# A change to a kernel

A Trainium2 kernel in raw Bass. Each change is traced through the code before it is run; then its result is given, and at the end why.

## The inputs

From the reference program:

~~~python
kernel_name = 'mk_gnn_ffn_d2_gnn_r8_5fb8da'
~~~

The reference program's inputs, by name, type and shape:

~~~text
x: float32 [6250, 256]
src: int32 [100000]
dst: int32 [100000]
L0_gnn_weight: float32 [256, 256]
L0_gnn_attn_l: float32 [4, 64]
L0_gnn_attn_r: float32 [4, 64]
L0_ffn_router_w1: float32 [256, 128]
L0_ffn_router_b1: float32 [128]
L0_ffn_router_w2: float32 [128, 6]
L0_ffn_router_b2: float32 [6]
L0_ffn_expert_w1: float32 [6, 256, 256]
L0_ffn_expert_b1: float32 [6, 256]
L0_ffn_expert_w2: float32 [6, 256, 256]
L0_ffn_expert_b2: float32 [6, 256]
L0_ffn_expert_w3: float32 [6, 256, 256]
L0_ffn_expert_b3: float32 [6, 256]
L1_gnn_W: float32 [256, 256]
L1_gnn_att_src: float32 [4, 64]
L1_gnn_att_dst: float32 [4, 64]
L1_gnn_bias: float32 [256]
L1_ffn_Wg: float32 [256, 8]
L1_ffn_bg: float32 [8]
L1_ffn_W1: float32 [8, 256, 1024]
L1_ffn_b1: float32 [8, 1024]
L1_ffn_W2: float32 [8, 1024, 256]
L1_ffn_b2: float32 [8, 256]
~~~

## The kernel

This version passes the check below. Parts that the changes do not touch are left out, as marked.

~~~python
import concourse.bass as bass
from concourse import mybir
from contextlib import ExitStack
F32 = mybir.dt.float32
I32 = mybir.dt.int32
F32R = mybir.dt.float32r
BF16 = mybir.dt.bfloat16
ALU = mybir.AluOpType
ACT = mybir.ActivationFunctionType
AX = mybir.AxisListType
P = 128
NODES, DIM = 6250, 256
EDGES = 100000
HEADS, CH = 4, 64
TILES = -(-NODES // P)
TAIL = NODES - (TILES - 1) * P
BODY = 7
TRIPS = TILES // BODY
assert TRIPS * BODY == TILES
KC = DIM // P
EPS = 1e-5
MT = 256
SUB = MT // P
E0, H0, R0 = 6, 256, 128
E1, H1 = 8, 1024
TO, WHICH, SHARE = DIM, DIM + 1, DIM + 3
WIDE0, WIDE1 = DIM + 1, DIM + 5
NODEROWS = TILES * P
MAXT = -(-NODES // MT)
CAP = (MAXT + 1) * MT
NT = (2 * NODES) // MT + E1 + 2
# ... lines 32 to 38 stand in the diff
EROWS = 125
ECOLS = EDGES // EROWS
GPR = ECOLS // GRAN
SEG = SE // GRAN
MAXSTEPS = -(-NGRAN // SEG)
HUGE = 1.0e30
class Shared:
    pass
def lift(eng, sems):
    for s in sems:
        eng.sem_inc(s, 1)
def freed(eng, sem, n):
    eng.wait_ge(sem, n + 1)
class Chain:
    def __init__(self, eng, sem, base=0):
        self.eng, self.sem, self.base, self.n = eng, sem, base, 0
    def mark(self, ins):
        self.n += 1
        ins.then_inc(self.sem, 1)
    def settle(self):
        self.eng.wait_ge(self.sem, self.base + self.n)
    def link(self, ins):
        self.mark(ins)
        self.settle()
def gnn_moe(nc, out, x, src, dst, L0_gnn_weight, L0_gnn_attn_l, L0_gnn_attn_r, L0_ffn_router_w1, L0_ffn_router_b1, L0_ffn_router_w2, L0_ffn_router_b2, L0_ffn_expert_w1, L0_ffn_expert_b1, L0_ffn_expert_w2, L0_ffn_expert_b2, L0_ffn_expert_w3, L0_ffn_expert_b3, L1_gnn_W, L1_gnn_att_src, L1_gnn_att_dst, L1_gnn_bias, L1_ffn_Wg, L1_ffn_bg, L1_ffn_W1, L1_ffn_b1, L1_ffn_W2, L1_ffn_b2):
    with ExitStack() as whole:
        K = Shared()
        K.nc = nc
        def tools(stack, tag):
            def sb(name, shape, dt=F32):
                return stack.enter_context(nc.sbuf_tensor(f"{tag}_{name}", shape, dt))
            def pb(name, shape, dt=F32):
                return stack.enter_context(nc.psum_tensor(f"{tag}_{name}", shape, dt))
            used = []
            bank = K.banks[K.phase % 2]
            K.phase += 1
            K.last_used, K.used = K.used, used
            def sem(name, software=False):
                if software:
                    return whole.enter_context(nc.semaphore(f"{tag}_{name}"))
                if len(used) == len(bank):
                    bank.append(whole.enter_context(nc.semaphore(f"phase{(K.phase - 1) % 2}_{len(bank)}")))
                used.append(bank[len(used)])
                return used[-1]
# ... lines 83 to 86 left out
        K.banks, K.phase, K.used = ([], []), 0, []
        K.clear_last = clear_last
        K.tools = tools
        sb, pb, sem = tools(whole, "g")
        def dram(name, shape, dt=F32):
            return nc.dram_tensor(name, shape, dt, kind="Internal").ap()
        K.T0 = dram("xt_ar", [TILES * P, DIM + 4])
        K.AL = dram("al", [TILES * P, 4])
        K.T1 = dram("h_as", [TILES * P, DIM + 4])
        K.XS = {tag: dram(f"slot_rows_{tag}", [DUMP + 2 * P, wide]) for tag, wide in (("e0", WIDE0), ("e1", WIDE1))}
        K.out = out
        K.YS = dram("expert_out", [2 * NODEROWS + 2 * MT, DIM])
        K.SRCP = dram("src_padded", [EDGES + SE], I32)
        K.DSTP = dram("dst_padded", [EDGES + SE])
        K.GR = dram("granule_range", [2, NGRAN])
        K.RT = dram("tile_range", [TILES, 2])
        K.X = sb("x", [P, TILES, DIM])
        K.ident = sb("ident", [P, P])
        K.iota = sb("iota", [P, 512])
        K.pid = sb("pid", [P, 1])
        K.valid = sb("valid", [P, 1])
        K.valids = sb("valids", [P, TILES, 1])
        K.dump = sb("dump", [P, TILES, 2])
        K.vneg = sb("vneg", [P, 1])
        K.eps = sb("eps", [P, 1])
        K.tri = sb("tri", [P, P], BF16)
        K.ones = sb("ones", [P, P], BF16)
        K.onesf = sb("onesf", [P, max(TILES, NT)])
        K.POS = sb("slot_of", [P, TILES, 2], I32)
        K.TE = sb("slot_tiles", [P, NT, 3], I32)
        K.WT = sb("weight_of", [P, TILES, 2])
        K.PADS = sb("pads", [P, E1], I32)
        K.LAST = sb("last_pair", [P, 1], I32)
        K.ET = sb("edge_steps", [1, TILES, 3], I32)
        K.AD = sb("as_ad", [P, TILES, 8])
        K.dstI = sb("dst_first", [P, TILES], I32)
        K.srcI = sb("src_first", [P, TILES], I32)
        K.rawA = sb("raw_first", [P, KC * H1])
        K.rawL = sb("raw_last", [P, (H1 // P) * DIM])
        K.BA = sb("bias_hidden", [P, E1 * (H1 // P)])
        K.BL = sb("bias_last", [P, E1, DIM])
        K.weights = {"e0": Weights(K, "e0", sem, E0, H0, (L0_ffn_expert_w1, L0_ffn_expert_b1), (L0_ffn_expert_w3, L0_ffn_expert_b3),
                                   (L0_ffn_expert_w2, L0_ffn_expert_b2)),
                     "e1": Weights(K, "e1", sem, E1, H1, (L1_ffn_W1, L1_ffn_b1), (L1_ffn_W2, L1_ffn_b2))}
        K.w0 = sb("project_first", [P, KC, DIM + 8])
        K.att0 = sb("attend_first", [P, 2, DIM])
        K.w0_in = sem("project_first_in", software=True)
        K.x_in = [sem(f"x_in{b}", software=True) for b in range(2)]
        K.index_in = sem("index_in", software=True)
        K.x, K.src, K.dst = x, src, dst
# ... lines 137 to 142 left out
        experts(K, "e0", E0, H0, ACT.Relu, True)
# ... lines 144 to 162 left out
def setup(K, src, dst, first):
    nc = K.nc
    with ExitStack() as stack:
        sb, pb, sem = K.tools(stack, "s")
        vdump = sb("vdump", [P, 2])
        zero = sb("zero", [P, DIM])
        dload = sb("dload", [EROWS, ECOLS], I32)
        dflt = sb("dflt", [EROWS, ECOLS])
        rng = sb("rng", [EROWS, 2, GPR])
        padf = sb("padf", [P, SE // P])
        padi = sb("padi", [P, SE // P], I32)
        made = sem("made")
        dst_in = sem("dst_in")
        ready = sem("ready")
        stored = sem("stored")
        with nc.Block() as block:
# ... lines 179 to 193 left out
            def _(v):
# ... lines 195 to 213 left out
                v.wait_ge(dst_in, 16)
# ... lines 215 to 220 left out
            def _(sp):
                sp.dma_start(dload[:, :], dst.rearrange("(p e) -> p e", p=EROWS)).then_inc(dst_in, 16)
# ... lines 223 to 225 left out
            def _(act):
                act.dma_start(K.SRCP[0:EDGES].rearrange("(p e) -> p e", p=EROWS),
                              src.rearrange("(p e) -> p e", p=EROWS)).then_inc(stored, 16)
                act.wait_ge(ready, 6)
                act.dma_start(K.SRCP[EDGES:EDGES + SE].rearrange("(p e) -> p e", p=P), padi[:, :]).then_inc(stored, 16)
                act.dma_start(K.DSTP[EDGES:EDGES + SE].rearrange("(p e) -> p e", p=P), padf[:, :]).then_inc(stored, 16)
# ... lines 232 to 235 left out
                act.dma_start(K.DSTP[0:EDGES].rearrange("(p e) -> p e", p=EROWS), dflt[:, :]).then_inc(stored, 16)
# ... lines 237 to 240 left out
class EdgeRanges:
    def __init__(self, K, sb, sem):
        self.K = K
        self.idx = sb("idx", [TILES, NGRAN])
# ... lines 245 to 257 left out
        K = self.K
        sp.dma_start(self.lo[:, :], K.GR[0:1, :].rearrange("o g -> (o g)").partition_broadcast(TILES)).then_inc(self.ranges_in, 16)
        sp.dma_start(self.hi[:, :], K.GR[1:2, :].rearrange("o g -> (o g)").partition_broadcast(TILES)).then_inc(self.ranges_in, 16)
    def number(self, gp):
        self.K.nc.gpsimd.iota(self.idx[:, :], pattern=[[1, NGRAN]], base=0, channel_multiplier=0,
                              allow_small_or_imprecise_dtypes=True).then_inc(self.index_made, 1)
    def turn(self, sp):
        K = self.K
# ... lines 266 to 269 left out
    def spans(self, v):
        nc, K = self.K.nc, self.K
        lo, hi, idx, first, last, span, cnt, cmp = self.lo, self.hi, self.idx, self.first, self.last, self.span, self.cnt, self.cmp
# ... lines 273 to 280 left out
        ch.link(nc.vector.tensor_tensor(lo[:, :], lo[:, :], idx[:, :], ALU.add))
        ch.link(nc.vector.scalar_tensor_tensor(hi[:, :], idx[:, :], 1.0, hi[:, :], ALU.add, ALU.mult))
# ... lines 283 to 291 left out
        nc, K = self.K.nc, self.K
# ... lines 293 to 299 left out
def project(K, tag, pre, gat_weights=None, router=None, gate=None):
    nc = K.nc
    with ExitStack() as stack:
        sb, pb, sem = K.tools(stack, tag)
# ... lines 304 to 317 left out
        else:
            bias = sb("bias", [P, NC])
            E = NC
            wide = WIDE0 if router else WIDE1
            XS = K.XS["e0" if router else "e1"]
# ... lines 323 to 336 left out
            before = sb("before", [P, E], BF16)
# ... lines 338 to 381 left out
        passed = sem("passed")
# ... lines 383 to 398 left out
        lifts = (rows_used, o_ready, pT_ready, y_kept, pO_ready, yT_ready, rh_ready, og_free)
# ... lines 400 to 413 left out
        def tables(ch):
# ... lines 415 to 417 left out
            v.sem_inc(count_in, 1)
# ... lines 419 to 425 left out
            ch.link(V.tensor_tensor(cmp[:, :, :], cnt[:, :].rearrange("p (e o) -> p e o", o=1).to_broadcast([P, E, MAXT]),
                                    kt[:, :].rearrange("p (o k) -> p o k", o=1).to_broadcast([P, E, MAXT]), ALU.is_gt))
# ... lines 428 to 433 left out
            ch.link(V.tensor_tensor(cj[:, :, :], end[:, :].rearrange("p (o e) -> p o e", o=1).to_broadcast([P, NT, E]),
                                    K.iota[:, 0:NT].rearrange("p (j o) -> p j o", o=1).to_broadcast([P, NT, E]), ALU.is_le))
# ... lines 436 to 439 left out
            ch.link(V.tensor_tensor(cj[:, :, :], cj[:, :, :], skip[:, :].rearrange("p (o e) -> p o e", o=1).to_broadcast([P, NT, E]), ALU.mult))
# ... lines 441 to 461 left out
        def tiles(t, n):
            return slice(t, t + n) if isinstance(t, int) else bass.ds(t, n)
        with nc.Block() as block:
            @block.sync
            def _(sp):
# ... lines 467 to 484 left out
                if pre == "load":
                    K.weights["e0"].load_biases(sp)
# ... lines 487 to 493 left out
                if routed:
                    if gate:
                        with sp.Fori(0, TRIPS - 1) as i:
                            r0 = sp.snap(i * (BODY * P))
                            freed(sp, y_kept, i * BODY + BODY)
                            sp.sem_inc(passed, 1)
                            sp.dma_start(K.out[bass.ds(r0, BODY * P), :].rearrange("(t p) c -> p t c", p=P),
                                         K.X[:, bass.ds(i * BODY, BODY), :]).then_inc(stored, 16)
                            sp.wait_ge(stored, sp.snap(i * 16 + 16))
                            sp.sem_inc(passed, 1)
# ... lines 504 to 511 left out
                    for e, r0 in enumerate([*ends, E * CAP]):
                        at = slice(r0, r0 + MT) if e == E else bass.ds(r0, MT)
                        sp.dma_start(XS[at, :].rearrange("(s p) d -> p s d", p=P), pad[:, e % 2, :, :]).then_inc(padded, 16)
                    sp.wait_ge(padded, 16 * (E + 1))
                def store(i):
                    r0, half = i * (BODY * P), (i % 2) * BODY
                    if not isinstance(i, int):
                        r0, half = sp.snap(r0), sp.snap(half)
                        rows, part = bass.ds(r0, BODY * P), bass.ds(half, BODY)
                    else:
                        rows, part = slice(r0, r0 + BODY * P), slice(half, half + BODY)
                    n_st = (i + 1) * (32 if pre == "load" else 16)
                    if not isinstance(i, int):
                        n_st = sp.snap(n_st)
# ... lines 526 to 529 left out
                    else:
                        sp.dma_start(K.T1[rows, :].rearrange("(t p) c -> p t c", p=P), og[:, part, 0:DIM + 4]).then_inc(stored, 16)
                    sp.wait_ge(stored, n_st)
                    sp.sem_inc(passed, 1)
                def free(i):
                    sp.wait_ge(o_ready, i * BODY + (BODY + 2) if isinstance(i, int) else sp.snap(i * BODY + (BODY + 2)))
                    sp.sem_inc(og_free, 1)
                if pre == "load":
                    with sp.Fori(0, TRIPS) as i:
                        store(i)
                        with sp.If(i < TRIPS - 1):
# ... lines 541 to 552 left out
            def _(gp):
                lift(gp, lifts)
# ... lines 555 to 559 left out
                def gather(i):
                    for j in range(BODY):
                        t = i * BODY + j
                        freed(gp, rows_used, max(0, t - BODY + 1))
                        gp.indirect_dma_start(rows[:, j, :], None, K.T0,
                                              bass.IndirectOffsetOnAxis(ap=K.dstI[:, t:t + 1], axis=0)).then_inc(gathered[j], 16)
                        gp.indirect_dma_start(left[:, j, :], None, K.AL,
                                              bass.IndirectOffsetOnAxis(ap=K.srcI[:, t:t + 1], axis=0)).then_inc(gathered[j], 16)
                def scatter(i, k):
# ... lines 569 to 572 left out
                    for t in range(i * BODY, (i + 1) * BODY):
                        gp.indirect_dma_start(XS, bass.IndirectOffsetOnAxis(ap=K.POS[:, t, k:k + 1], axis=0),
                                              Y[:, t, :], None).then_inc(sent[k], 16)
                if pre == "load":
# ... lines 577 to 579 left out
                    K.weights["e0"].load_first(gp)
# ... lines 581 to 597 left out
            def _(v):
                if gat_weights:
                    ch = Chain(v, w_ready)
                    v.wait_ge(w_in, 16 * n_w)
                    for k in range(KC):
                        ch.link(nc.vector.tensor_tensor(prod[:, :, :], att[:, :, :],
                                                        w[:, k:k + 1, 0:DIM].to_broadcast([P, 2, DIM]), ALU.mult))
                        ch.link(nc.vector.tensor_reduce(w[:, k, DIM:DIM + 8],
                                                        prod[:, :, :].rearrange("p n (h c) -> p (n h) c", h=HEADS),
# ... lines 607 to 620 left out
                def update(i):
# ... lines 622 to 626 left out
                    if pre == "attn0":
# ... lines 628 to 632 left out
                        nc.vector.tensor_tensor(z[:, :, :], z[:, :, :], z1[:, :, :].to_broadcast([P, BODY, 4]),
# ... lines 634 to 637 left out
                        ch.link(nc.vector.tensor_tensor(z[:, :, :], z[:, :, :], z1[:, :, :].to_broadcast([P, BODY, 4]), ALU.mult))
                        for j in range(BODY):
                            ch.mark(nc.vector.tensor_tensor(
                                mix[:, j, :].rearrange("p (h c) -> p h c", h=HEADS),
                                rows[:, j, 0:DIM].rearrange("p (h c) -> p h c", h=HEADS),
                                z[:, j, :].rearrange("p (h o) -> p h o", o=1).to_broadcast([P, HEADS, CH]), ALU.mult))
                        ch.settle()
                        for j in range(BODY):
                            ch.mark(nc.vector.tensor_reduce(
                                tmp[:, j, :].rearrange("p (c o) -> p c o", o=1),
                                mix[:, j, :].rearrange("p (h c) -> p c h", h=HEADS), AX.X, ALU.add))
                        ch.settle()
                        for j in range(BODY):
                            Xt = K.X[:, tiles(t0 + j, 1), :].rearrange("p o (h c) -> p (o h) c", h=HEADS)
                            nc.vector.tensor_tensor(Xt, Xt, tmp[:, j:j + 1, :].to_broadcast([P, HEADS, CH]),
                                                    ALU.add).then_inc(rows_used, 1)
                        freed(v, rows_used, i * BODY + BODY)
                        v.sem_inc(passed, 1)
                    if pre == "combine":
# ... lines 657 to 662 left out
                        for j in range(BODY):
                            last = V.scalar_tensor_tensor(K.X[:, t0 + j, :], rows[:, b, 1, j, :], K.WT[:, t0 + j, 1:2], K.X[:, t0 + j, :], ALU.mult, ALU.add)
# ... lines 665 to 669 left out
                    v.sem_inc(passed, 1)
# ... lines 671 to 686 left out
                def place(i):
# ... lines 688 to 691 left out
                    V.tensor_tensor(lg[:, :, :], pO[0][:, 0:BODY * E].rearrange("p (t e) -> p t e", e=E),
                                    bias[:, :].rearrange("p (o e) -> p o e", o=1).to_broadcast([P, BODY, E]), ALU.add).then_inc(o_ready, 1)
                    freed(v, o_ready, i + 1)
                    te = [P, BODY, E]
                    def of_expert(ap):
                        return ap[:, :].rearrange("p (o e) -> p o e", o=1).to_broadcast(te)
                    val = lg
                    if router:
                        ch.link(V.tensor_reduce(r[:, :, :], lg[:, :, :], AX.X, ALU.max))
                        V.tensor_tensor(p[:, :, :], lg[:, :, :], r[:, :, :].to_broadcast(te), ALU.subtract).then_inc(exp_in, 1)
# ... lines 702 to 704 left out
                        ch.link(V.tensor_tensor(p[:, :, :], p[:, :, :], r[:, :, :].to_broadcast(te), ALU.mult))
                        val = p
                    for k in range(2):
                        best = top[:, :, k:k + 1] if gate else K.WT[:, tiles(t0, BODY), k:k + 1]
                        ch.link(V.tensor_reduce(best, val[:, :, :], AX.X, ALU.max))
                        ch.link(V.tensor_tensor(c[0][:, :, :], val[:, :, :], best.to_broadcast(te), ALU.is_equal))
# ... lines 711 to 714 left out
                        ch.link(V.tensor_tensor(M[k][:, :, :], c[0][:, :, :], r[:, :, :].to_broadcast(te), ALU.is_equal))
# ... lines 716 to 719 left out
                    for k in range(2):
                        ch.mark(V.tensor_tensor(M[k][:, :, :], M[k][:, :, :], K.valids[:, tiles(t0, BODY), :].to_broadcast(te), ALU.mult))
# ... lines 722 to 742 left out
                    if router and (not isinstance(i, int) or i > 0):
# ... lines 744 to 749 left out
                def trip(i):
                    if not isinstance(i, int) or i + 1 < TRIPS:
                        norm(i + 1)
                    if routed:
                        place(i)
                    if not isinstance(i, int) or i + 2 < TRIPS:
# ... lines 756 to 763 left out
                else:
                    with v.Fori(1, TRIPS - 3) as i:
# ... lines 766 to 776 left out
            def _(act):
# ... lines 778 to 787 left out
                with act.Fori(0, TRIPS) as i:
                    t0 = i * BODY
                    half = act.snap((i % 2) * BODY) if gat_weights else None
                    def take(j):
                        if gat_weights:
                            if j == 0:
                                with act.If(i > 1):
                                    act.wait_ge(og_free, i)
                                    act.sem_inc(passed, 1)
                            freed(act, pO_ready, i * BODY + j + 1)
                            if pre != "load":
                                nc.scalar.activation(K.AD[:, bass.ds(t0 + j, 1), :].rearrange("p o d -> p (o d)"),
                                                     pO[j % 2][:, DIM:DIM + 8], ACT.Copy)
                            nc.scalar.activation(og[:, bass.ds(half + j, 1), :].rearrange("p o d -> p (o d)"), pO[j % 2][:, 0:NC], ACT.Copy).then_inc(o_ready, 1)
# ... lines 802 to 805 left out
                    for j in range(BODY):
                        freed(act, pT_ready, i * BODY + j + 1)
                        nc.scalar.activation(yT[:, j, :, :].rearrange("p k m -> p (k m)"), pT[j % 2][:, 0:KC * P],
                                             ACT.Copy).then_inc(yT_ready, 1)
                        if not gat_weights:
                            nc.scalar.activation(Y[:, bass.ds(t0 + j, 1), 0:DIM].rearrange("p o d -> p (o d)"), yg[:, j, :],
                                                 ACT.Copy).then_inc(y_kept, 1)
# ... lines 813 to 817 left out
                        if gate and j == BODY - 3:
                            with act.If(i > 0):
                                shares(i)
                        if j == BODY - 2:
                            with act.If(i < TRIPS - 1):
# ... lines 823 to 835 left out
            def _(pe):
# ... lines 837 to 864 left out
                def count(i):
                    pe.wait_ge(masks, i + 1)
                    nc.tensor.matmul(pr[:, 0:BODY * E], K.tri[:, :], Mb[:, :, :].rearrange("p t e -> p (t e)"), start=True, stop=False)
                    for j in range(BODY - 1):
                        n = BODY - 1 - j
                        nc.tensor.matmul(pr[:, (j + 1) * E:BODY * E].rearrange("p (t e) -> p t e", e=E), K.ones[:, :],
                                         Mb[:, j:j + 1, :].to_broadcast([P, n, E]), start=False, stop=False)
                    nc.tensor.matmul(pr[:, 0:BODY * E].rearrange("p (t e) -> p t e", e=E), K.ones[:, :],
                                     before[:, :].rearrange("p (o e) -> p o e", o=1).to_broadcast([P, BODY, E]),
                                     start=False, stop=True).then_inc(ranks, 1)
                def trip(i):
                    for j in range(BODY + 2):
# ... lines 877 to 882 left out
                        if routed and j == 2 and not isinstance(i, int):
# ... lines 884 to 889 left out
                with pe.Fori(1, TRIPS) as i:
# ... lines 891 to 896 left out
class Weights:
    def __init__(self, K, tag, sem, E, H, first, last, middle=None):
        HC = H // P
# ... lines 900 to 916 left out
    def load(self, gp, k, e):
        w, rows = self.of[k]
        if isinstance(e, int):
            at = slice(e * rows, (e + 1) * rows)
        else:
            row = self.nc.s_assert_within(gp.snap(e * rows), 0, w.shape[0] - rows, skip_runtime_bounds_check_because=
                                          "an expert's successor is loaded only where there is one")
            at = bass.ds(row, rows)
        gp.dma_start(self.raw[k], w[at, :].rearrange("(k p) h -> p k h", p=P)).then_inc(self.loaded[k], 16)
# ... lines 926 to 934 left out
def experts(K, tag, E, H, func, deep):
    nc = K.nc
    HC = H // P
# ... lines 938 to 941 left out
    with ExitStack() as stack:
        sb, pb, sem = K.tools(stack, tag)
# ... lines 944 to 951 left out
        to_all = sb("to_all", [P, NT, SUB], I32)
# ... lines 953 to 955 left out
        to = [sb(f"to{b}", [P, SUB], I32) for b in range(2)]
# ... lines 957 to 980 left out
        passed = sem("passed")
# ... lines 982 to 986 left out
        def field(eng, t, c, top):
            at = slice(t, t + 1) if isinstance(t, int) else bass.ds(t, 1)
            return eng.value_load(K.TE[0:1, at, c:c + 1].rearrange("o a b -> o (a b)"), min_val=0, max_val=top)
        def expert(eng, t):
            return field(eng, t, 0, E - 1)
        def begins(eng, t):
            return eng.If(field(eng, t, 2, 1) > 0)
# ... lines 994 to 1001 left out
        with nc.Block() as block:
            @block.gpsimd
            def _(gp):
                lift(gp, (wl_split, ob_free, ob_free))
                def landed(n):
                    for s in range(SUB):
                        gp.wait_ge(sent[s], n * 16)
                    gp.sem_inc(passed, 1)
                def scatter(t, b):
                    for s in range(SUB):
# ... lines 1012 to 1014 left out
                        gp.sem_inc(passed, 1)
                        at = bass.IndirectOffsetOnAxis(ap=to[b][:, s:s + 1], axis=0)
                        if deep:
                            gp.indirect_dma_start(K.YS, at, ob[b][:, s, :], None).then_inc(sent[s], 16)
                        else:
                            gp.indirect_dma_start(K.out, at, ob[b][:, s, :], None, bounds_check=NODES - 1, oob_is_err=False,
                                                  compute_op=ALU.add).then_inc(sent[s], 16)
                def next_first(e):
                    freed(gp, wa_split, (e + 1) * NP)
                    gp.sem_inc(passed, 1)
                    with gp.If(e < E - 1):
                        W.load(gp, "a", e + 1)
                def next_middle(e):
                    freed(gp, wm_split, e + 1)
                    gp.sem_inc(passed, 1)
                    with gp.If(e < E - 1):
                        W.load(gp, "m", e + 1)
                def split_last(e):
                    gp.wait_ge(W.loaded["l"], e * 16 + 16)
                    gp.sem_inc(passed, 1)
# ... lines 1035 to 1038 left out
                def next_last(e):
                    freed(gp, wl_split, (e + 1) * NP)
                    gp.sem_inc(passed, 1)
                    with gp.If(e < E - 1):
                        W.load(gp, "l", e + 1)
                def trip(i, b):
                    t = i * 2 + b
                    freed(gp, tile_done, t + 1)
                    gp.sem_inc(passed, 1)
# ... lines 1048 to 1058 left out
                    if b == 0:
                        with gp.If(i > 0):
                            landed(t)
                            gp.sem_inc(ob_free, 1)
                    else:
                        landed(t)
                        gp.sem_inc(ob_free, 1)
# ... lines 1066 to 1075 left out
                with gp.Fori(0, gp.snap(last + 1)) as i:
                    trip(i, 0)
                    trip(i, 1)
                landed(last * 2 + 2)
            @block.sync
            def _(sp):
                def rows(i, b):
                    t = i * 2 + b
                    r0 = field(sp, t, 1, BLANK)
                    if not isinstance(i, int) or i > 0:
                        freed(sp, to_ready, t - 1)
                    sp.dma_start(xs[b][:, :, :], XS[bass.ds(r0, MT), :].rearrange("(s p) d -> p s d", p=P)).then_inc(x_in[b], 16)
# ... lines 1088 to 1090 left out
                with sp.Fori(1, sp.snap(last + 1)) as i:
# ... lines 1092 to 1097 left out
            def _(pe):
# ... lines 1099 to 1102 left out
                def turn(t, q, b):
                    pe.wait_ge(x_in[b], q * 16 + 16)
                    if not isinstance(t, int) or t >= 2:
# ... lines 1106 to 1160 left out
                with pe.Fori(0, last) as i:
# ... lines 1162 to 1166 left out
            def _(act):
                def highs(w, t, before, done):
                    e = 0 if isinstance(t, int) and t == 0 else expert(act, t)
                    act.wait_ge(W.loaded[w], e * 16 + 16)
                    raw, to, signal = (rawA, WA[0], wa_high) if w == "a" else (rawM, WM[0], wm_high)
                    if not isinstance(t, int) or t > 0:
                        freed(act, done, t * HC)
                    act.sem_inc(passed, 1)
                    for p in range(NP):
                        nc.scalar.activation(columns(to, p), columns(raw, p), ACT.Copy).then_inc(signal, 1)
                def units(t, b, to, bias, base, ready, h_done, l_done, used):
                    e = expert(act, t)
                    freed(act, *used)
                    for u in range(HC):
                        freed(act, ready, t * HC + (u + 1))
                        slot_free(act, l_done, t * HC + u)
                        at = bias[:, bass.ds(e * HC + u, 1)]
                        n = base + u % RING
                        nc.scalar.activation(full[n][:, :], pH[n][:, 0:MT], func, bias=at)
                        nc.scalar.activation(to[b][0][:, u, :], pH[n][:, 0:MT], func, bias=at).then_inc(h_done, 1)
                def x_highs(t, b):
                    freed(act, pX_ready, t + 1)
                    if not isinstance(t, int) or t >= 2:
                        freed(act, f_ready, (t - 1) * HC)
                    nc.scalar.activation(xT[b][0][:, :, :], pX[b][:, :, :], ACT.Copy).then_inc(x_high, 1)
                def scale(t):
                    at = slice(t, t + 1) if isinstance(t, int) else bass.ds(t, 1)
# ... lines 1194 to 1196 left out
                    for s in range(SUB):
                        nc.scalar.activation(scaled[:, s, :], pO[s][:, 0:DIM], ACT.Copy,
                                             scale=share[:, at, s:s + 1].rearrange("p o s -> p (o s)")).then_inc(scaled_ready, 1)
                def trip(i, b, begin, between, end):
# ... lines 1201 to 1203 left out
                    if begin:
                        t = r + D
                        used = (tile_done, t - 1) if not deep else (m_ready, (t - 1) * HC)
                        if isinstance(t, int):
# ... lines 1208 to 1212 left out
                    if between:
                        t = r + 1
                        used = (tile_done, 0) if isinstance(t, int) else (tile_done, t - 1)
# ... lines 1216 to 1221 left out
                act.sem_inc(fh_ready, RING)
                act.sem_inc(mh_ready, RING)
# ... lines 1224 to 1233 left out
                with act.Fori(0, last) as i:
# ... lines 1235 to 1239 left out
            def _(v):
# ... lines 1241 to 1244 left out
                def lows(w, t):
                    e = 0 if isinstance(t, int) and t == 0 else expert(v, t)
# ... lines 1247 to 1254 left out
                def shares(t, b):
                    at = slice(t, t + 1) if isinstance(t, int) else bass.ds(t, 1)
                    freed(v, pX_ready, t + 1)
                    if deep:
                        V.tensor_copy(to_all[:, at, :].rearrange("p o s -> p (o s)"), xs[b][:, :, TO]).then_inc(to_ready, 1)
# ... lines 1260 to 1262 left out
                    V.scalar_tensor_tensor(picked[:, :, :], xs[b][:, :, WHICH:WHICH + 2], K.iota[:, bass.ds(e, 1)], xs[b][:, :, SHARE:SHARE + 2],
                                           ALU.is_equal, ALU.mult).then_inc(picked_ready, 1)
                    v.wait_ge(picked_ready, t + 1)
                    V.tensor_reduce(share[:, at, :].rearrange("p o s -> p (o s)").rearrange("p (s o) -> p s o", o=1),
                                    picked[:, :, :], AX.X, ALU.add).then_inc(share_ready, 1)
                    V.tensor_copy(to_all[:, at, :].rearrange("p o s -> p (o s)"), xs[b][:, :, TO]).then_inc(to_ready, 1)
                def o_out(t, b):
# ... lines 1270 to 1272 left out
                    V.tensor_copy(to[b][:, :], to_all[:, bass.ds(t, 1), :].rearrange("p o s -> p (o s)"))
                    if deep:
                        freed(v, tile_done, t + 1)
                    for s in range(SUB):
                        if deep:
                            V.tensor_tensor(ob[b][:, s, :], pO[s][:, 0:DIM], W.bias["l"][:, bass.ds(e, 1), :].rearrange("p o d -> p (o d)"),
# ... lines 1279 to 1281 left out
                        V.scalar_tensor_tensor(ob[b][:, s, :], W.bias["l"][:, bass.ds(e, 1), :].rearrange("p o d -> p (o d)"),
                                               share[:, bass.ds(t, 1), s:s + 1].rearrange("p o s -> p (o s)"), scaled[:, s, :],
# ... lines 1284 to 1302 left out
                v.sem_inc(fl_ready, RING)
                v.sem_inc(ml_ready, RING)
# ... lines 1305 to 1313 left out
                    trip(-1, 0, True, False, False)
                trip(-1, 1, True, deep, False)
                with v.Fori(0, last) as i:
                    trip(i, 0, True, deep, True)
                    trip(i, 1, True, deep, True)
                trip(last, 0, False if deep else "last", deep, True)
                trip(last, 1, False, False, True)
def attention(K, bias_in):
    nc = K.nc
    J = range(len(CHUNKS))
    with ExitStack() as stack:
        sb, pb, sem = K.tools(stack, "at")
        gm = sb("gm", [P, HEADS])
        gt = sb("gt", [P, HEADS])
        adm = sb("adm", [P, TILES, 8])
        exs = sb("exs", [P, TILES, HEADS])
        pm = sem("pm")
        gm_ready = sem("gm_ready")
        gm_all = sem("gm_all")
        self_z = sem("self_z")
        with nc.Block() as block:
            @block.vector
            def _(v):
                V = nc.vector
                ch = Chain(v, pm)
                AS, ADs = K.AD[:, :, 0:4], K.AD[:, :, 4:8]
                ch.mark(V.tensor_reduce(gm[:, :].rearrange("p (h o) -> p h o", o=1),
                                        K.AD[:, 0:TILES - 1, 0:4].rearrange("p t h -> p h t"), AX.X, ALU.max))
                ch.link(V.tensor_scalar(gt[:, :], K.AD[:, TILES - 1, 0:4], K.vneg[:, 0:1], None, ALU.add))
                V.tensor_tensor(gm[:, :], gm[:, :], gt[:, :], ALU.max).then_inc(gm_ready, 1)
                v.wait_ge(gm_all, 1)
                ch.link(V.tensor_copy(adm[:, :, 0:4], ADs))
                ch.link(V.tensor_tensor(adm[:, :, 4:8], ADs, gt[:, :].rearrange("p (o h) -> p o h", o=1).to_broadcast([P, TILES, HEADS]), ALU.add))
                ch.link(V.scalar_tensor_tensor(adm[:, :, 4:8], adm[:, :, 4:8], 0.2, adm[:, :, 4:8], ALU.mult, ALU.max))
                ch.link(V.tensor_tensor(exs[:, :, :], AS, ADs, ALU.add))
                ch.link(V.scalar_tensor_tensor(exs[:, :, :], exs[:, :, :], 0.2, exs[:, :, :], ALU.mult, ALU.max))
                ch.link(V.tensor_tensor(exs[:, :, :], exs[:, :, :], adm[:, :, 4:8], ALU.subtract))
                V.tensor_scalar(exs[:, :, :], exs[:, :, :], 0.0, None, ALU.min).then_inc(self_z, 1)
            @block.gpsimd
            def _(gp):
                gp.wait_ge(gm_ready, 1)
                nc.gpsimd.partition_all_reduce(gt[:, :], gm[:, :], P, bass.bass_isa.ReduceOp.max).then_inc(gm_all, 1)
            @block.scalar
            def _(act):
# ... lines 1358 to 1369 stand in the diff
        res = sb("res", [P, DIM])
        rec = sb("rec", [P, HEADS])
        pAd = [pb(f"pAd{j}", [P, 512]) for j in J]
        pAgg = pb("pAgg", [P, 512])
        pIds = pb("pIds", [P, 512])
        TI = pIds[:, 0:P]
        pEx = [pIds[:, P + j * 64:P + (j + 1) * 64] for j in J]
# ... lines 1377 to 1384 stand in the diff
        own_in = sem("own_in")
        own_used = sem("own_used")
        cur_ready = sem("cur_ready")
        ad_ready = sem("ad_ready")
        scored = [sem(f"scored{j}") for j in J]
        ex_ready = sem("ex_ready")
        msg_ready = sem("msg_ready")
        acc_done = sem("acc_done")
        turned = sem("turned")
        ot_ready = sem("ot_ready")
# ... lines 1395 to 1401 stand in the diff
            n = eng.value_load(K.ET[0:1, at, 1:2].rearrange("o a b -> o (a b)"), min_val=1, max_val=MAXSTEPS)
            s0 = eng.value_load(K.ET[0:1, at, 2:3].rearrange("o a b -> o (a b)"), min_val=0, max_val=TILES * MAXSTEPS)
            return n, s0
        with nc.Block() as block:
            @block.sync
            def _(sp):
                sp.dma_start(bias[:, :], bias_in.partition_broadcast(P)).then_inc(bias_ld, 16)
                with sp.Fori(0, TILES) as t:
# ... lines 1410 to 1428 stand in the diff
                lift(gp, lifts)
# ... lines 1430 to 1436 stand in the diff
                            gp.indirect_dma_start(G[j][:, c, :], None, K.T1,
                                                  bass.IndirectOffsetOnAxis(ap=idx[j][:, c:c + 1], axis=0)).then_inc(gathered[j], 16)
            @block.vector
            def _(v):
# ... lines 1441 to 1449 stand in the diff
                    c = CHUNKS[j]
                    v.wait_ge(gathered[j], s * (16 * c) + 16 * c)
                    v.wait_ge(ad_ready, s * NJ + j + 1)
                    ad = pAd[j][:, 0:8 * c].rearrange("p (c k) -> p c k", k=8)
                    ch.link(V.tensor_tensor(Z[j][:, :, :], G[j][:, :, DIM:DIM + 4], ad[:, :, 0:4], ALU.add))
                    ch.link(V.scalar_tensor_tensor(Z[j][:, :, :], Z[j][:, :, :], 0.2, Z[j][:, :, :], ALU.mult, ALU.max))
                    ch.link(V.tensor_tensor(Z[j][:, :, :], Z[j][:, :, :], ad[:, :, 4:8], ALU.subtract))
                    V.tensor_scalar(Z[j][:, :, :], Z[j][:, :, :], 0.0, None, ALU.min).then_inc(scored[j], 1)
                def weigh(s, j):
                    c = CHUNKS[j]
                    v.wait_ge(ex_ready, s * NJ + j + 1)
                    rows = G[j][:, :, 0:DIM].rearrange("p c (h k) -> p c h k", h=HEADS)
                    ex = pEx[j][:, 0:4 * c].rearrange("p (c h o) -> p c h o", h=HEADS, o=1).to_broadcast([P, c, HEADS, CH])
                    V.tensor_tensor(rows, rows, ex, ALU.mult).then_inc(msg_ready, 1)
                def first_group(ch, s):
                    one_hots(s, 0)
                    one_hots(s, 1)
                    scores(ch, s, 0)
                    weigh(s, 0)
                def other_groups(ch, s):
                    one_hots(s, 2)
                    scores(ch, s, 1)
                    weigh(s, 1)
                    scores(ch, s, 2)
                    weigh(s, 2)
                def absorb(s):
                    freed(v, agg_done[NJ - 1], s)
                    V.tensor_tensor(ACC[:, :], ACC[:, :], pAgg[:, 0:DIM + 4], ALU.add).then_inc(acc_done, 1)
                    freed(v, acc_done, s)
                def finalize(ch, t):
                    ch.link(V.tensor_scalar(rec[:, :], ACC[:, DIM:DIM + 4], 1e-30, None, ALU.add))
                    ch.link(V.reciprocal(rec[:, :], rec[:, :]))
                    ch.link(V.tensor_tensor(res[:, :].rearrange("p (h k) -> p h k", h=HEADS),
                                            ACC[:, 0:DIM].rearrange("p (h k) -> p h k", h=HEADS),
                                            rec[:, :].rearrange("p (h o) -> p h o", o=1).to_broadcast([P, HEADS, CH]), ALU.mult))
                    ch.link(V.tensor_tensor(res[:, :], res[:, :], bias[:, :], ALU.add))
                    Xt = K.X[:, bass.ds(t, 1), :].rearrange("p o d -> p (o d)")
                    ch.mark(V.scalar_tensor_tensor(Xt, res[:, :], 0.0, Xt, ALU.max, ALU.add))
                def tile(t, before):
                    n, s0 = tile_steps(v, t)
                    ch = Chain(v, chain, t * START + before * END + s0 * STEP)
                    ch.mark(V.tensor_scalar(TI, TI, float(P), None, ALU.add))
                    V.tensor_copy(cur[:, :], adm[:, bass.ds(t, 1), :].rearrange("p o k -> p (o k)")).then_inc(cur_ready, 1)
                    ch.settle()
                    first_group(ch, s0)
# ... lines 1495 to 1507 stand in the diff
                        with v.Fori(1, n) as g:
                            s = v.snap(s0 + g)
                            cs = Chain(v, chain, (t + 1) * START + t * END + s * STEP)
                            first_group(cs, s)
# ... lines 1512 to 1517 stand in the diff
                tile(0, 0)
                with v.Fori(1, TILES) as t:
                    tile(t, t - 1)
                n, s0 = tile_steps(v, TILES - 1)
                s = v.snap(s0 + n)
                absorb(s)
                ch = Chain(v, chain, TILES * START + (TILES - 1) * END + s * STEP)
                finalize(ch, TILES - 1)
            @block.scalar
            def _(act):
                def keep_turned(s, j):
                    for h, (a, z) in enumerate(((0, 3), (3, CHUNKS[j]))):
                        act.wait_ge(turned, s * (2 * NJ) + (2 * j + h + 1))
                        nc.scalar.activation(OT[j][:, a:z, :].rearrange("n c p -> n (c p)"), pTr[h][:, 0:(z - a) * P],
                                             ACT.Copy).then_inc(ot_ready, 1)
                def exps(s, j):
                    freed(act, scored[j], s + 1)
# ... lines 1535 to 1552 stand in the diff
                            last = nc.tensor.transpose(pTr[h][:, (c - a) * P:(c - a + 1) * P], OH[j][:, c, :], K.ident[:, :])
                        last.then_inc(turned, 1)
                def destinations(s, j):
                    freed(pe, ot_ready, s * (2 * NJ) + 2 * j + 2)
                    freed(pe, scored[j], s)
                    for c in range(CHUNKS[j]):
                        last = nc.tensor.matmul(pAd[j][:, 8 * c:8 * c + 8], OT[j][:, c, :], cur[:, :], start=True, stop=True)
                    last.then_inc(ad_ready, 1)
                def aggregate(s, j):
                    pe.wait_ge(msg_ready, s * NJ + j + 1)
                    for c in range(CHUNKS[j]):
                        last = nc.tensor.matmul(pAgg[:, 0:DIM + 4], OH[j][:, c, :], G[j][:, c, :],
                                                start=(j == 0 and c == 0), stop=(j == NJ - 1 and c == CHUNKS[j] - 1))
                    last.then_inc(agg_done[j], 1)
                with pe.Fori(0, TILES) as t:
                    n, s0 = tile_steps(pe, t)
                    pe.wait_ge(cur_ready, t + 1)
                    pe.sem_inc(passed, 1)
                    with pe.Fori(0, n) as g:
                        s = pe.snap(s0 + g)
                        turn(s, 0)
                        turn(s, 1)
                        destinations(s, 0)
                        destinations(s, 1)
                        freed(pe, acc_done, s)
                        aggregate(s, 0)
                        turn(s, 2)
                        destinations(s, 2)
                        aggregate(s, 1)
                        aggregate(s, 2)
_INS = ['x', 'src', 'dst', 'L0_gnn_weight', 'L0_gnn_attn_l', 'L0_gnn_attn_r', 'L0_ffn_router_w1', 'L0_ffn_router_b1',
        'L0_ffn_router_w2', 'L0_ffn_router_b2', 'L0_ffn_expert_w1', 'L0_ffn_expert_b1', 'L0_ffn_expert_w2',
        'L0_ffn_expert_b2', 'L0_ffn_expert_w3', 'L0_ffn_expert_b3', 'L1_gnn_W', 'L1_gnn_att_src', 'L1_gnn_att_dst',
        'L1_gnn_bias', 'L1_ffn_Wg', 'L1_ffn_bg', 'L1_ffn_W1', 'L1_ffn_b1', 'L1_ffn_W2', 'L1_ffn_b2']
def kernel(**inputs):
    import numpy as _np
    import concourse.bacc as _bacc
    from concourse import mybir as _mybir
    from concourse.bass_utils import run_bass_kernel_spmd as _run
    nc = _bacc.Bacc("TRN2", target_bir_lowering=False, num_devices=1)
    arrays, args = {}, {}
    for name in _INS:
        a = _np.ascontiguousarray(inputs[name])
        arrays[f"in_{name}_dram"] = a
        args[name] = nc.dram_tensor(f"in_{name}_dram", a.shape, _mybir.dt.from_np(a.dtype), kind="ExternalInput").ap()
# ... lines 1598 to 1601 left out
~~~

## The check

Each version is built for the chip and then run in the instruction-level simulator with its race detector on. The run must end, and the outputs must be finite and agree with the reference within bounds. A version can fail by a data race, a semaphore race, a deadlock, NaN or inf, wrong values, a read of memory that it has not written, or a refusal by the build. The simulator fills memory that was never written with NaN and refuses most reads of bytes that still belong to an earlier tile.

## Change 1, to the kernel above

~~~diff
--- before.py
+++ after.py
@@ -32,7 +32,9 @@
 BLANK = max(E0, E1) * CAP
 DUMP = BLANK + MT
 CHUNKS = (6, 6, 5)
-OFFS = (0, 6 * P, 12 * P)
+OFFS = (0, 6, 12)
+ALL = sum(CHUNKS)
+DEPTH = 4
 SE = sum(CHUNKS) * P
 GRAN = 32
 NGRAN = EDGES // GRAN
@@ -1358,12 +1360,13 @@
                 act.wait_ge(self_z, 1)
                 nc.scalar.activation(exs[:, :, :], exs[:, :, :], ACT.Exp)
         idx = [sb(f"idx{j}", [P, CHUNKS[j]], I32) for j in J]
-        dcol = [sb(f"dcol{j}", [P, CHUNKS[j]]) for j in J]
+        edge_src = sb("edge_src", [P, DEPTH, ALL], I32)
+        edge_dst = sb("edge_dst", [P, DEPTH, ALL])
         G = [sb(f"G{j}", [P, CHUNKS[j], DIM + 4]) for j in J]
         OH = [sb(f"OH{j}", [P, CHUNKS[j], P]) for j in J]
         OT = [sb(f"OT{j}", [P, CHUNKS[j], P]) for j in J]
         Z = [sb(f"Z{j}", [P, CHUNKS[j], HEADS]) for j in J]
-        own = sb("own", [P, DIM + 4])
+        own = sb("own", [P, DEPTH, DIM + 4])
         cur = sb("cur", [P, 8])
         ACC = sb("ACC", [P, DIM + 4])
         bias = sb("bias", [P, DIM])
@@ -1377,8 +1380,9 @@
         pTr = [pb(f"pTr{h}", [P, 512]) for h in range(2)]
         bias_ld = sem("bias_ld")
         init = sem("init")
-        src_in = [sem(f"src_in{j}") for j in J]
-        dst_in = [sem(f"dst_in{j}") for j in J]
+        src_in = sem("src_in")
+        dst_in = sem("dst_in")
+        src_kept = [sem(f"src_kept{j}") for j in J]
         gathered = [sem(f"gathered{j}", software=True) for j in J]
         onehots = [sem(f"onehots{j}") for j in J]
         agg_done = [sem(f"agg_done{j}") for j in J]
@@ -1395,7 +1399,7 @@
         chain = sem("chain")
         passed = sem("passed")
         NJ = len(CHUNKS)
-        lifts = (own_used, acc_done, ot_ready, *scored, *onehots, *agg_done)
+        lifts = (acc_done, ot_ready, *scored, *onehots[0:NJ - 1], *agg_done)
         START, STEP, END = 2, 3 * NJ, 5
         def tile_steps(eng, t):
             at = slice(t, t + 1) if isinstance(t, int) else bass.ds(t, 1)
@@ -1410,19 +1414,29 @@
                     n, s0 = tile_steps(sp, t)
                     base = sp.value_load(K.ET[0:1, bass.ds(t, 1), 0:1].rearrange("o a b -> o (a b)"), min_val=0, max_val=EDGES - GRAN)
                     r0 = sp.snap(t * P)
-                    freed(sp, own_used, t)
-                    sp.dma_start(own[:, :], K.T1[bass.ds(r0, P), :]).then_inc(own_in, 16)
+                    place = sp.snap(t % DEPTH)
+                    sp.wait_ge(own_used, t + 1)
+                    sp.sem_inc(passed, 1)
+                    sp.dma_start(own[:, bass.ds(place, 1), :].rearrange("p o c -> p (o c)"), K.T1[bass.ds(r0, P), :]).then_inc(own_in, 16)
                     with sp.Fori(0, n) as g:
                         s = sp.snap(s0 + g)
                         e0 = nc.s_assert_within(sp.snap(base + g * SE), 0, EDGES, skip_runtime_bounds_check_because=
                                                 "a step begins before its tile's last edge, and SE edges of padding follow the last")
-                        at = [sp.snap(e0 + OFFS[j]) for j in J]
-                        for j in J:
-                            ne = CHUNKS[j] * P
-                            freed(sp, scored[j], s)
-                            sp.dma_start(idx[j][:, :], K.SRCP[bass.ds(at[j], ne)].rearrange("(p c) -> p c", p=P)).then_inc(src_in[j], 16)
-                            freed(sp, onehots[j], s)
-                            sp.dma_start(dcol[j][:, :], K.DSTP[bass.ds(at[j], ne)].rearrange("(p c) -> p c", p=P)).then_inc(dst_in[j], 16)
+                        slot = sp.snap(s % DEPTH)
+                        landed = sp.snap(s * 16 + 16)
+                        sp.wait_ge(src_kept[NJ - 1], s + 1)
+                        sp.sem_inc(passed, 1)
+                        sp.dma_start(edge_src[:, bass.ds(slot, 1), :].rearrange("p o c -> p (o c)"),
+                                     K.SRCP[bass.ds(e0, SE)].rearrange("(p c) -> p c", p=P)).then_inc(src_in, 16)
+                        sp.wait_ge(onehots[NJ - 1], s + 1)
+                        sp.sem_inc(passed, 1)
+                        sp.dma_start(edge_dst[:, bass.ds(slot, 1), :].rearrange("p o c -> p (o c)"),
+                                     K.DSTP[bass.ds(e0, SE)].rearrange("(p c) -> p c", p=P)).then_inc(dst_in, 16)
+                        sp.wait_ge(src_in, landed)
+                        sp.wait_ge(dst_in, landed)
+                        sp.sem_inc(passed, 1)
+                    sp.wait_ge(own_in, sp.snap(t * 16 + 16))
+                    sp.sem_inc(passed, 1)
                 K.clear_last(sp)
             @block.gpsimd
             def _(gp):
@@ -1430,7 +1444,7 @@
                 n, s0 = tile_steps(gp, TILES - 1)
                 with gp.Fori(0, gp.snap(s0 + n)) as s:
                     for j in J:
-                        gp.wait_ge(src_in[j], s * 16 + 16)
+                        gp.wait_ge(src_kept[j], s + (1 + (DEPTH if j == NJ - 1 else 0)))
                         freed(gp, agg_done[j], s)
                         gp.sem_inc(passed, 1)
                         for c in range(CHUNKS[j]):
@@ -1441,9 +1455,12 @@
                 V = nc.vector
                 def one_hots(s, j):
                     c = CHUNKS[j]
-                    v.wait_ge(dst_in[j], s * 16 + 16)
+                    slot = v.snap(s % DEPTH)
+                    if j == 0:
+                        v.wait_ge(dst_in, s * 16 + 16)
                     freed(v, agg_done[j], s)
-                    V.tensor_tensor(OH[j][:, :, :], dcol[j][:, :].rearrange("p (c o) -> p c o", o=1).to_broadcast([P, c, P]),
+                    at = edge_dst[:, bass.ds(slot, 1), OFFS[j]:OFFS[j] + c].rearrange("p o c -> p (o c)")
+                    V.tensor_tensor(OH[j][:, :, :], at.rearrange("p (c o) -> p c o", o=1).to_broadcast([P, c, P]),
                                     TI.rearrange("p (o n) -> p o n", o=1).to_broadcast([P, c, P]),
                                     ALU.is_equal).then_inc(onehots[j], 1)
                 def scores(ch, s, j):
@@ -1495,13 +1512,14 @@
                     if not isinstance(t, int):
                         absorb(s0)
                         finalize(ch, t - 1)
+                    own_t = own[:, bass.ds(t % DEPTH if isinstance(t, int) else v.snap(t % DEPTH), 1), 0:DIM].rearrange("p o c -> p (o c)")
                     ex_t = exs[:, bass.ds(t, 1), :].rearrange("p o h -> p (o h)")
                     v.wait_ge(own_in, t * 16 + 16)
                     V.tensor_tensor(ACC[:, 0:DIM].rearrange("p (h k) -> p h k", h=HEADS),
-                                    own[:, 0:DIM].rearrange("p (h k) -> p h k", h=HEADS),
+                                    own_t.rearrange("p (h k) -> p h k", h=HEADS),
                                     ex_t.rearrange("p (h o) -> p h o", o=1).to_broadcast([P, HEADS, CH]), ALU.mult).then_inc(own_used, 1)
                     ch.link(V.tensor_copy(ACC[:, DIM:DIM + 4], ex_t))
-                    freed(v, own_used, t + 1)
+                    v.wait_ge(own_used, t + (1 + DEPTH))
                     other_groups(ch, s0)
                     assert ch.n == START + STEP + (0 if isinstance(t, int) else END)
                     with v.If(n > 1):
@@ -1512,6 +1530,8 @@
                             absorb(s)
                             other_groups(cs, s)
                             assert cs.n == STEP
+                v.sem_inc(own_used, DEPTH)
+                v.sem_inc(onehots[NJ - 1], DEPTH)
                 V.tensor_scalar(TI, K.iota[:, 0:P], -float(P), None, ALU.add).then_inc(init, 1)
                 v.wait_ge(init, 1)
                 v.wait_ge(bias_ld, 16)
@@ -1535,18 +1555,34 @@
                     nc.scalar.activation(G[j][:, :, DIM:DIM + 4], Z[j][:, :, :], ACT.Exp)
                     nc.scalar.activation(pEx[j][:, 0:4 * CHUNKS[j]].rearrange("p (c h) -> p c h", h=HEADS), Z[j][:, :, :],
                                          ACT.Exp).then_inc(ex_ready, 1)
+                def keep_sources(s, j):
+                    slot = act.snap(s % DEPTH) if not isinstance(s, int) else s % DEPTH
+                    act.wait_ge(src_in, s * 16 + 16)
+                    act.sem_inc(passed, 1)
+                    nc.scalar.activation(idx[j][:, :], edge_src[:, bass.ds(slot, 1), OFFS[j]:OFFS[j] + CHUNKS[j]].rearrange("p o c -> p (o c)"),
+                                         ACT.Copy).then_inc(src_kept[j], 1)
+                act.sem_inc(src_kept[NJ - 1], DEPTH)
+                for j in J:
+                    keep_sources(0, j)
                 n, s0 = tile_steps(act, TILES - 1)
-                with act.Fori(0, act.snap(s0 + n)) as s:
+                total = act.snap(s0 + n)
+                with act.Fori(0, total) as s:
+                    def next_sources(j):
+                        with act.If(s < act.snap(total - 1)):
+                            keep_sources(act.snap(s + 1), j)
                     keep_turned(s, 0)
                     keep_turned(s, 1)
                     exps(s, 0)
+                    next_sources(0)
                     keep_turned(s, 2)
                     exps(s, 1)
+                    next_sources(1)
                     exps(s, 2)
+                    next_sources(2)
             @block.tensor
             def _(pe):
                 def turn(s, j):
-                    freed(pe, onehots[j], s + 1)
+                    pe.wait_ge(onehots[j], s + (2 if j < NJ - 1 else 1 + DEPTH))
                     for h, (a, z) in enumerate(((0, 3), (3, CHUNKS[j]))):
                         freed(pe, ot_ready, s * (2 * NJ) + max(0, 2 * j + h - 1))
                         for c in range(a, z):
~~~

### Trace

1. Hunks in order.
 - Constants: OFFS becomes column offsets (0, 6, 12); ALL = 17; DEPTH = 4.
 - Buffers: `dcol` goes; `edge_src` and `edge_dst` [P, 4, 17] come; `own` grows to [P, 4, 260]. No PSUM tensor changes.
 - Semaphores: one `src_in`, one `dst_in`, three `src_kept`.
 - `lifts` drops `own_used` and `onehots[2]`.
 - sync: one source load and one destination load per step into slot s % 4, own rows into slot t % 4, landing waits after each.
 - gpsimd: waits on `src_kept[j]`.
 - vector: `one_hots` reads a slot; `own_t`; the own_used wait is t + 5; two sem_inc of DEPTH.
 - scalar: `keep_sources` copies a slot's columns into `idx[j]`.
 - tensor: `turn` waits s + 2 or s + 5.

2. Does the new edge layout still pair source with destination? SE = 17 * 128 = 2176, and both loads use `[bass.ds(e0, SE)].rearrange("(p c) -> p c", p=P)`, so partition p, column c is edge e0 + 17p + c in both. `keep_sources` and `one_hots` both cut `OFFS[j]:OFFS[j] + CHUNKS[j]`: 0:6, 6:12, 12:17. Each of the 2176 edges appears once. The order among groups differs from before, but aggregation sums over all groups, so only float rounding order moves. The largest e0 is EDGES, and SRCP and DSTP hold EDGES + SE. In bounds.

3. Are the lift counts right for `src_kept[2]`? `act.sem_inc(src_kept[NJ - 1], DEPTH)` gives 4, then +1 per kept step. For step 0, sync waits for 1, met by the lift; step 3 waits for 4, met; step 4 waits for 5, so keep_sources(0, 2) must have completed before slot 0 is rewritten. Step 50 waits for 51: 47 keeps done, steps 0 to 46; slot 2 last held step 46. Correct. gpsimd waits s + 1 for j = 0, 1 (no lift) and s + 5 for j = 2. Correct.

4. Sync's source wait names only j = 2. Could keeps 0 and 1 of that step still be reading? All three run on ScalarE, in the order 0, 1, 2, and step s's first two precede the third. The Trainium skill's PSUM page gives ScalarE a strict FIFO queue, and between them lie exps and keep_turned. For step 0 they are three back-to-back ACTIVATEs; the slot is rewritten only at step 4, after ScalarE's third completes. Closed by FIFO order.

5. `onehots[2]`: vector adds 4, then one per one_hots(s, 2). Sync at step 4 needs 5, hence one_hots(0, 2) complete, and one_hots(0, 0) and (0, 1) precede it on VectorE with chained ops settled between. `turn(s, 2)` on tensor needs s + 5 = 4 + (s + 1); `turn(s, 0)` needs s + 2 = gpsimd lift 1 + (s + 1). These agree with `lifts`, which keeps `*onehots[0:NJ - 1]`. The 4 and the later increments all come from vector in program order, so no second engine can meet the wait by a different route.

6. `own_used`: sync waits t + 1. t = 0..3 pass on the lift of 4; t = 4 needs 5, which is tile 0's ACC multiply, the only reader of slot 0. Vector's `v.wait_ge(own_used, t + (1 + DEPTH))` equals 4 + (t + 1), its own just-issued multiply. Middle tile 20: sync needs 21, hence 17 uses (tiles 0 to 16), and slot 0 last held tile 16. Good. `t % DEPTH` for int 0 goes to `bass.ds(0, 1)`, as `exs[:, bass.ds(t, 1), :]` already does at tile(0, 0).

7. Two DMAs in flight on one semaphore? The DMA page warns that a later DMA can fill an earlier count. Sync issues source load s (+16), destination load s (+16 on another semaphore), then waits `src_in` and `dst_in` for s * 16 + 16 before step s + 1. One DMA per semaphore is outstanding. `own_in` is waited to t * 16 + 16 at the end of each tile before the next own load. The waits by act and vector at s * 16 + 16 are therefore unambiguous.

8. `idx[j]` is now written by ScalarE: can keep_sources(s + 1, j) overwrite indices still being read by gathers of step s? `next_sources(j)` follows `exps(s, j)`, which does `freed(act, scored[j], s + 1)`. `scored[j]` is raised by vector after `v.wait_ge(gathered[j], s * (16 * c) + 16 * c)`, so every gather of group j has landed. For j = 0, s = 0: scored[0] must be 2 = lift + 1, after 96 on gathered[0]. That chain orders the write. Conversely the gather waits for src_kept[j] before reading. First use: step 0's three keeps stand before the loop. Last: `If(s < total - 1)` stops step total from being kept, and no such load exists.

9. vector's destination wait is only for j = 0. Do groups 1 and 2 get it? one_hots(s, 0) always comes first, in first_group, for both s0 and the inner loop; one_hots(s, 1) and (s, 2) follow on the same engine with the data already landed by the same DMA.

10. Is there a cycle? act in step s, after exps(s, 0), waits src_in for step s + 1. Sync issues that after src_kept[2] >= s + 2 (keeps up to s - 3) and onehots[2] >= s + 2 (one_hots up to s - 3), and perhaps own_used >= t + 2 for tile t + 1, which is tile t - 3's use. All are behind act's present step. Sync's other waits are only for its own DMAs. At start: vector and act issue their sem_inc before any wait on sync, sync loads step 0, act keeps it, gpsimd gathers (agg_done lifted), vector's init needs only bias_ld. vector's one_hots(s + 1, 0) needs dst_in of s + 1, loaded under the same conditions. gathered for s + 1, j = 0 needs act's keep inside step s, which needs scored(s, 0) only. No loop closes.

11. New operands: an ACTIVATE Copy from int32 SBUF to int32 SBUF. The Trainium skill says ScalarE computes in fp32; indices lie below 6250, exact. Whether the builder objects to int32 there is not stated. Slices with a dynamic middle dim of size one and a column subrange are merged by rearrange as `Y[:, bass.ds(t0 + j, 1), 0:DIM]` is. one_hots has one SBUF and one PSUM input, as before.

12. Space: growth is 272 + 272 + 3120 - 68 = 3596 bytes per partition; the total is not formed here. The count of semaphores that attention asks for falls by one. `act.If` compares two registers, whose support is not shown.

13. Nothing found fails. The riskiest access is the ScalarE write of `idx[j]` for step s + 1 against gathers of step s, closed by `freed(act, scored[j], s + 1)` behind vector's gathered wait. Residual doubts are space and the builder's treatment of the int32 copy. The forecast is a pass.

Verdict before the run: it passes the check (chance of passing: 83 in 100).

### Result

The version passed the check.

## Why change 1 passed

A near version failed with a semaphore race:

~~~text
SemaphoreRace: SP (I-5906) waits for semaphore $133 phase0_13 >= 1, which can be met by DVE (I-6071) (incremented it to 3) and also by Pool (I-5973) (incremented it to 4): on hardware the wait may pass after either.
~~~

From that version to this one:

~~~diff
--- before.py
+++ after.py
@@ -1400,5 +1400,5 @@
         passed = sem("passed")
         NJ = len(CHUNKS)
-        lifts = (acc_done, ot_ready, *scored, *onehots, *agg_done)
+        lifts = (acc_done, ot_ready, *scored, *onehots[0:NJ - 1], *agg_done)
         START, STEP, END = 2, 3 * NJ, 5
         def tile_steps(eng, t):
@@ -1532,5 +1532,5 @@
                             assert cs.n == STEP
                 v.sem_inc(own_used, DEPTH)
-                v.sem_inc(onehots[NJ - 1], DEPTH - 1)
+                v.sem_inc(onehots[NJ - 1], DEPTH)
                 V.tensor_scalar(TI, K.iota[:, 0:P], -float(P), None, ALU.add).then_inc(init, 1)
                 v.wait_ge(init, 1)
~~~

The likeliest place to break is the credit scheme on `onehots[NJ - 1]`. Sync waits on it before rewriting an `edge_dst` slot: `sp.wait_ge(onehots[NJ - 1], s + 1)`. With DEPTH = 4 the initial credit must be 4, and then one more comes per `one_hots(s, 2)`.

Here all of it comes from one engine: `v.sem_inc(onehots[NJ - 1], DEPTH)` plus vector's own later increments. `lifts` takes only `*onehots[0:NJ - 1]`, so Pool never touches this semaphore. At s = 4 sync needs 5, so `one_hots(0, 2)` has completed before slot 0 is reused.

The near version kept the same sum but split it. Pool lifted every entry of `*onehots` by 1, and vector added `DEPTH - 1` = 3. The message names that pair: SP's wait for >= 1, the s = 0 case, could be met by DVE (to 3) or by Pool (to 4). The rule, from the message, is that a wait must not be meetable by either of two unordered increments of different engines, even where the total is right. Because the total stays 4, whether the split would spoil data on a chip was not run.

`src_kept[NJ - 1]` (scalar only) and `own_used` (vector only, removed from `lifts`) follow the same single-engine form.

The trace in hindsight. Step 5 decided it: it counted the lift of 4 and noted that "no second engine can meet the wait by a different route", the very property the near version lost. Steps 3 and 6 did the counts for `src_kept[2]` and `own_used`, and step 8 closed the `idx[j]` reuse. The recounts hold: 96 on `gathered[0]`, 47 keeps at step 50, 17 uses at tile 20, 3596 bytes of growth.

Step 10 reaches a true conclusion but is inexact in two places. Sync issues the source load of step s + 1 before its own wait for `onehots[2]` >= s + 2, which holds back only the destination load; the last `onehots[2]` wait ahead of that source load is step s's, for s + 1. The keep of step s + 1 for j = 0 needs more than `scored(s, 0)`: it also needs `keep_turned(s, 0)` and `keep_turned(s, 1)` ahead of it and `src_in` of step s + 1, and its gather needs `agg_done[0]` of step s. None of these closes a cycle. Step 4 leans on ScalarE's strict FIFO queue, which the PSUM page states as queue order. Step 12 did not form the total. The result settles its space doubt, the build's acceptance of the int32 Copy in step 11, and the two-register `act.If`, for the build and simulator only.

To carry over. When a change gives a buffer several slots through initial semaphore credit, check that the credit comes first and all later increments are on compute instructions of the same engine, or that each increment a wait does not count is ordered after that wait or after the increments it counts, and that an old lift of that semaphore on another engine without such an order is removed, not merely that the total is right.
